# First version of a hand-synchronised raw Bass kernel: context-5 convolution with batch norm, 13-wide neighbourhood attention, and a top-2-of-8 expert FFN

A Trainium2 kernel in raw Bass, reviewed for correctness before it was run.

## The reference

~~~python
import numpy as np
import jax
import jax.numpy as jnp
def _softmax(x, axis=-1):
    return jax.nn.softmax(x, axis=axis)
def _gelu(x):
    return jax.nn.gelu(x, approximate=True)
def _silu(x):
    return jax.nn.silu(x)
def _sigmoid(x):
    return jax.nn.sigmoid(x)
def _layernorm(x, axis=-1, eps=1e-05):
    m = jnp.mean(x, axis=axis, keepdims=True)
    v = jnp.var(x, axis=axis, keepdims=True)
    return (x - m) / jnp.sqrt(v + eps)
def _scatter_add(tgt, idx, src, axis=0):
    return tgt.at[idx].add(src)
def _segment_sum(src, seg, n):
    return jax.ops.segment_sum(src, seg, n)
kernel_name = 'mk_audio_tower_d1_tok_audfeat512_r4_aff45f'
def setup_inputs(seed: int=0):
    np.random.seed(seed)
    _w = jnp.asarray
    def _rec_inputs():
        import jax
        import jax.numpy as jnp
        _rk = jax.random.key(seed)
        x = 3.78913e-05 + 1.00016 * jax.random.normal(jax.random.fold_in(_rk, 1), (32, 256, 64), jnp.float32)
        return x
    x = _rec_inputs()
    def _L0_tok_setup():
        import jax, jax.numpy as jnp
        import numpy as np
        CONTEXT = 5
        DILATION = 1
        EPS = 1e-05
        key = jax.random.key(seed)
        k1, k2, k3 = jax.random.split(key, 3)
        B, T, D, O = (64, 500, 64, 128)
        x = jax.random.normal(k1, (B, T, D), dtype=jnp.float32)
        K = D * CONTEXT
        W = jax.random.normal(k2, (O, K), dtype=jnp.float32) / np.sqrt(K).astype(np.float32)
        b = jax.random.normal(k3, (O,), dtype=jnp.float32) * 0.01
        gamma = jnp.ones((O,), dtype=jnp.float32)
        beta = jnp.zeros((O,), dtype=jnp.float32)
        return {'x': x, 'W': W, 'b': b, 'gamma': gamma, 'beta': beta}
    _L0_tok_all = _L0_tok_setup()
    _L0_tok_in = {k: v for k, v in _L0_tok_all.items() if k in ('W', 'b', 'gamma', 'beta')}
    del _L0_tok_all
    def _L0_attn_setup():
        import jax, jax.numpy as jnp
        import numpy as np
        NUM_HEADS = 16
        KERNEL_SIZE = 13
        key = jax.random.key(seed)
        ks = jax.random.split(key, 6)
        B, L, C = (4, 1024, 128)
        H, K = (NUM_HEADS, KERNEL_SIZE)
        x = jax.random.normal(ks[0], (B, L, C), dtype=jnp.float32)
        qkv_w = jax.random.normal(ks[1], (C, 3 * C), dtype=jnp.float32) * 0.02
        qkv_b = jnp.zeros((3 * C,), dtype=jnp.float32)
        rpb = jax.random.normal(ks[2], (H, 2 * K - 1), dtype=jnp.float32) * 0.02
        proj_w = jax.random.normal(ks[3], (C, C), dtype=jnp.float32) * 0.02
        proj_b = jnp.zeros((C,), dtype=jnp.float32)
        return {'x': x, 'qkv_w': qkv_w, 'qkv_b': qkv_b, 'rpb': rpb, 'proj_w': proj_w, 'proj_b': proj_b}
    _L0_attn_all = _L0_attn_setup()
    _L0_attn_in = {k: v for k, v in _L0_attn_all.items() if k in ('qkv_w', 'qkv_b', 'rpb', 'proj_w', 'proj_b')}
    del _L0_attn_all
    def _L0_ffn_setup():
        import jax, jax.numpy as jnp
        import numpy as np
        NUM_EXPERTS = 8
        TOP_K = 2
        HIDDEN = 128
        INTERMEDIATE = 512
        BATCH, SEQ = (8, 512)
        key = jax.random.key(seed)
        ks = jax.random.split(key, 7)
        s_in = 1.0 / np.sqrt(HIDDEN)
        s_mid = 1.0 / np.sqrt(INTERMEDIATE)
        return {'x': jax.random.normal(ks[0], (BATCH, SEQ, HIDDEN), jnp.float32), 'Wg': jax.random.normal(ks[1], (HIDDEN, NUM_EXPERTS), jnp.float32) * s_in, 'bg': jnp.zeros((NUM_EXPERTS,), jnp.float32), 'W1': jax.random.normal(ks[2], (NUM_EXPERTS, HIDDEN, INTERMEDIATE), jnp.float32) * s_in, 'b1': jnp.zeros((NUM_EXPERTS, INTERMEDIATE), jnp.float32), 'W2': jax.random.normal(ks[3], (NUM_EXPERTS, INTERMEDIATE, HIDDEN), jnp.float32) * s_mid, 'b2': jnp.zeros((NUM_EXPERTS, HIDDEN), jnp.float32)}
    _L0_ffn_all = _L0_ffn_setup()
    _L0_ffn_in = {k: v for k, v in _L0_ffn_all.items() if k in ('Wg', 'bg', 'W1', 'b1', 'W2', 'b2')}
    del _L0_ffn_all
    return {'x': x, 'L0_tok_W': _L0_tok_in['W'], 'L0_tok_b': _L0_tok_in['b'], 'L0_tok_gamma': _L0_tok_in['gamma'], 'L0_tok_beta': _L0_tok_in['beta'], 'L0_attn_qkv_w': _L0_attn_in['qkv_w'], 'L0_attn_qkv_b': _L0_attn_in['qkv_b'], 'L0_attn_rpb': _L0_attn_in['rpb'], 'L0_attn_proj_w': _L0_attn_in['proj_w'], 'L0_attn_proj_b': _L0_attn_in['proj_b'], 'L0_ffn_Wg': _L0_ffn_in['Wg'], 'L0_ffn_bg': _L0_ffn_in['bg'], 'L0_ffn_W1': _L0_ffn_in['W1'], 'L0_ffn_b1': _L0_ffn_in['b1'], 'L0_ffn_W2': _L0_ffn_in['W2'], 'L0_ffn_b2': _L0_ffn_in['b2']}
def reference(x, L0_tok_W, L0_tok_b, L0_tok_gamma, L0_tok_beta, L0_attn_qkv_w, L0_attn_qkv_b, L0_attn_rpb, L0_attn_proj_w, L0_attn_proj_b, L0_ffn_Wg, L0_ffn_bg, L0_ffn_W1, L0_ffn_b1, L0_ffn_W2, L0_ffn_b2):
    import jax
    import jax.numpy as jnp
    def _L0_tok_ref(x, W, b, gamma, beta):
        import jax, jax.numpy as jnp
        import numpy as np
        CONTEXT = 5
        DILATION = 1
        EPS = 1e-05
        B, T, D = x.shape
        new_T = T - DILATION * (CONTEXT - 1)
        win = jnp.concatenate([x[:, i * DILATION:i * DILATION + new_T, :] for i in range(CONTEXT)], axis=-1)
        y = jnp.einsum('btk,ok->bto', win, W) + b
        y = jax.nn.relu(y)
        mean = jnp.mean(y, axis=(0, 1))
        var = jnp.mean(jnp.square(y - mean), axis=(0, 1))
        y = (y - mean) * jax.lax.rsqrt(var + EPS) * gamma + beta
        return y
    def _L0_attn_ref(x, qkv_w, qkv_b, rpb, proj_w, proj_b):
        import jax, jax.numpy as jnp
        import numpy as np
        NUM_HEADS = 16
        KERNEL_SIZE = 13
        B, L, C = x.shape
        H, K = (NUM_HEADS, KERNEL_SIZE)
        hd = C // H
        scale = hd ** (-0.5)
        kh = K // 2
        qkv = (x @ qkv_w + qkv_b).reshape(B, L, 3, H, hd).transpose(2, 0, 3, 1, 4)
        q, k, v = (qkv[0] * scale, qkv[1], qkv[2])
        pos = jnp.arange(L)
        ni = jnp.clip(pos - kh, 0, L - K)
        idx = ni[:, None] + jnp.arange(K)[None, :]
        rpb_idx = (ni - pos + (K - 1))[:, None] + jnp.arange(K)[None, :]
        k_win = k[:, :, idx, :]
        v_win = v[:, :, idx, :]
        attn = jnp.einsum('bhld,bhlkd->bhlk', q, k_win) + rpb[:, rpb_idx][None]
        attn = jax.nn.softmax(attn, axis=-1)
        out = jnp.einsum('bhlk,bhlkd->bhld', attn, v_win)
        out = out.transpose(0, 2, 1, 3).reshape(B, L, C)
        return out @ proj_w + proj_b
    def _L0_ffn_ref(x, Wg, bg, W1, b1, W2, b2):
        import jax, jax.numpy as jnp
        import numpy as np
        NUM_EXPERTS = 8
        TOP_K = 2
        HIDDEN = 128
        INTERMEDIATE = 512
        BATCH, SEQ = (8, 512)
        B, S, H = x.shape
        xf = x.reshape(B * S, H)
        logits = xf @ Wg + bg
        probs = jax.nn.softmax(logits, axis=-1)
        _, top_idx = jax.lax.top_k(probs, TOP_K)
        mask = jnp.any(top_idx[:, :, None] == jnp.arange(NUM_EXPERTS)[None, None, :], axis=1)
        comb = probs * mask.astype(probs.dtype)
        out = jnp.zeros_like(xf)
        for e in range(NUM_EXPERTS):
            h = jax.nn.gelu(xf @ W1[e] + b1[e])
            y = h @ W2[e] + b2[e]
            out = out + comb[:, e:e + 1] * y
        return out.reshape(B, S, H)
    h = _L0_tok_ref(x, L0_tok_W, L0_tok_b, L0_tok_gamma, L0_tok_beta)
    h = h + _L0_attn_ref(_layernorm(h, axis=-1), L0_attn_qkv_w, L0_attn_qkv_b, L0_attn_rpb, L0_attn_proj_w, L0_attn_proj_b)
    h = h + _L0_ffn_ref(_layernorm(h, axis=-1), L0_ffn_Wg, L0_ffn_bg, L0_ffn_W1, L0_ffn_b1, L0_ffn_W2, L0_ffn_b2)
    return h
_drawn_inputs = setup_inputs
def setup_inputs(seed=0):
    import zlib
    import numpy as np
    out = dict(_drawn_inputs(seed))
    spreads = {'L0_tok_gamma': (1.0, 0.2),
     'L0_tok_beta': (0.0, 0.1),
     'L0_attn_qkv_b': (0.0, 0.1),
     'L0_attn_proj_b': (0.0, 0.1),
     'L0_ffn_bg': (0.0, 0.1),
     'L0_ffn_b1': (0.0, 0.294),
     'L0_ffn_b2': (0.0, 0.1)}
    factors = {'L0_tok_b': 4.67, 'L0_attn_rpb': 64.0}
    for name, (base, spread) in spreads.items():
        noise = np.random.default_rng([zlib.crc32(name.encode()), seed]).standard_normal(out[name].shape)
        drawn = base * np.exp(spread * noise) if base else spread * noise
        out[name] = jnp.asarray(drawn.astype(out[name].dtype))
    for name, factor in factors.items():
        out[name] = (out[name] * factor).astype(out[name].dtype)
    return out
~~~

## The kernel

A first version; none has passed the check yet.

The kernel keeps all 8064 tokens on chip and works through them in 16 chunks of 504. It runs the tap convolution with batch norm, then a four-stage pipeline of layer norm, QKV, windowed attention and projection, then the gate and the experts. Head sums and probability broadcasts become matmuls against 0/1 matrices, with probabilities scaled by 16384 and split into two fp16 parts. Large buffers are shared between phases (`pv = chan`, `zc = xnT`, `hid = qk`, expert weights behind `hid`), and the cross-engine edges are ordered by counting semaphores.

~~~python
import concourse.bass as bass
from concourse import mybir
from concourse.alu_op_type import AluOpType as ALU
from contextlib import ExitStack
F32 = mybir.dt.float32
F16 = mybir.dt.float16
ACT = mybir.ActivationFunctionType
AX = mybir.AxisListType
B, S, D = 32, 256, 64
TAPS = 5
L = S - TAPS + 1
C = 128
NTOK = B * L
HEADS, HD = 16, 8
KS = 13
HALF = KS // 2
NE, FF = 8, 512
FC = FF // C
EPS = 1e-5
QSCALE = float(HD) ** -0.5
CB = 2
CT = CB * L
NC = B // CB
TT = 126
TPC = CT // TT
NT = NC * TPC
SUB = 63
NG = CT // SUB
JA = 8
JB = KS - JA
SPB = L // SUB
PSCALE = 16384.0
ROWS = {0: 0, SPB: 1, SPB - 1: 2, 2 * SPB - 1: 3}
for _g in range(NG):
    if _g not in ROWS:
        ROWS[_g] = len(ROWS)
def view(t, parts, offset, *dims, part0=0):
    row = 1
    for n in t.shape[1:]:
        row *= n
    return bass.AP(tensor=t[:].tensor, offset=offset + part0 * row, ap=[[row, parts], *[list(d) for d in dims]])
def tower(nc, x, tok_W, tok_b, tok_gamma, tok_beta, qkv_w, qkv_b, rpb, proj_w, proj_b,
          Wg, bg, W1, b1, W2, b2, out):
    ctx = ExitStack()
    with ctx:
        def sb(name, shape, dt=F32):
            return ctx.enter_context(nc.sbuf_tensor(name, shape, dt))
        def sem(name):
            return ctx.enter_context(nc.semaphore(name))
        ident = sb("ident", [128, 128])
        head_window = sb("head_window", [128, 240])
        head_expand = sb("head_expand", [128, NG, 128], F16)
        rel_bias = sb("rel_bias", [128, 2 * KS - 1])
        bias = sb("bias", [128, KS, SUB])
        w_nat = sb("w_nat", [C, TAPS * D])
        w_tap = sb("w_tap", [128, 3, C])
        qkv_sb = sb("qkv_sb", [C, 3 * C])
        proj_sb = sb("proj_sb", [C, C])
        wg_sb = sb("wg_sb", [C, NE])
        bg_sb = sb("bg_sb", [TT, NE])
        b1_sb = sb("b1_sb", [C, NE, FC])
        b2_sb = sb("b2_sb", [TT, NE, C])
        cols = sb("cols", [C, 8])
        tok_b_c, gamma_c, beta_c, proj_b_c = (cols[:, i:i + 1] for i in range(4))
        qkv_b_c = cols[:, 4:7]
        qb_c = cols[:, 7:8]
        chan = sb("chan", [C, NTOK])
        tokens = sb("tokens", [TT, NT, C])
        ln_stats = sb("ln_stats", [TT, NT, 6])
        ln_a = sb("ln_a", [TT, NT])
        ln_b = sb("ln_b", [TT, NT])
        ln_c = sb("ln_c", [TT, NT])
        rstd = sb("rstd", [TT, NT])
        nmr = sb("nmr", [TT, NT])
        bn_st = sb("bn_st", [C, NC, 6])
        bn_mv = sb("bn_mv", [C, 2])
        bn_w = sb("bn_w", [C, 4])
        xin = [sb(f"xin{i}", [128, 4, 2 * D]) for i in range(4)]
        xT = [sb(f"xT{i}", [128, CB * S]) for i in range(2)]
        xn = [sb(f"xn{i}", [TT, TPC, C]) for i in range(2)]
        xnT = [sb(f"xnT{i}", [C, CT]) for i in range(2)]
        zc = xnT
        q = [sb(f"q{i}", [C, CT]) for i in range(2)]
        k = [sb(f"k{i}", [C, CT]) for i in range(2)]
        v = [sb(f"v{i}", [C, CT]) for i in range(2)]
        qk = [sb(f"qk{i}", [C, KS, CT]) for i in range(2)]
        pv = chan
        ysum = sb("ysum", [TT, 2, FF])
        w1_sb = view(qk[0], C, FC * CT, [FF, NE], [1, FF])
        w2_sb = view(qk[1], C, FC * CT, [FF, NE], [C, FC], [1, C])
        sc = sb("sc", [128, KS, SUB])
        ex = sb("ex", [128, KS, SUB])
        mx = sb("mx", [128, SUB])
        sm = sb("sm", [128, SUB])
        rs = sb("rs", [128, SUB])
        p_hi = sb("p_hi", [128, KS, SUB], F16)
        p_lo = sb("p_lo", [128, KS, SUB], F16)
        oT = sb("oT", [C, CT])
        gate = sb("gate", [TT, NT, NE])
        gA = sb("gA", [TT, NT, NE])
        gB = sb("gB", [TT, NT, NE])
        gC = sb("gC", [TT, NT, NE])
        expert_rank = sb("expert_rank", [TT, NE])
        hid = qk
        bank = [ctx.enter_context(nc.psum_tensor(f"bank{i}", [128, 512], F32)) for i in range(8)]
        s_par = sem("s_par")
        s_w = sem("s_w")
        s_experts = sem("s_experts")
        s_const = sem("s_const")
        s_wT = sem("s_wT")
        s_wtap = sem("s_wtap")
        s_bias = sem("s_bias")
        s_xin = [sem(f"s_xin{i}") for i in range(4)]
        s_xtail = sem("s_xtail")
        s_xTp = sem("s_xTp")
        s_xT = sem("s_xT")
        s_conv = sem("s_conv")
        s_relu = sem("s_relu")
        s_bnst = sem("s_bnst")
        s_bn = sem("s_bn")
        s_bnsq = sem("s_bnsq")
        s_zc = sem("s_zc")
        s_zT = sem("s_zT")
        s_tok = sem("s_tok")
        s_lnst = sem("s_lnst")
        s_ln = sem("s_ln")
        s_lnsq = sem("s_lnsq")
        s_xn = sem("s_xn")
        s_xnTp = sem("s_xnTp")
        s_xnT = sem("s_xnT")
        s_qkvp = sem("s_qkvp")
        s_qkv = sem("s_qkv")
        s_qk = sem("s_qk")
        s_score = sem("s_score")
        s_sc = sem("s_sc")
        s_exp = sem("s_exp")
        s_hi = sem("s_hi")
        s_px = sem("s_px")
        s_pv = sem("s_pv")
        s_proj = sem("s_proj")
        s_oT = sem("s_oT")
        s_oback = sem("s_oback")
        s_res = sem("s_res")
        s_attn = sem("s_attn")
        s_g = sem("s_g")
        s_gexp = sem("s_gexp")
        s_gxn = sem("s_gxn")
        s_gT = sem("s_gT")
        s_gxT = sem("s_gxT")
        s_gall = sem("s_gall")
        s_lg = sem("s_lg")
        s_lgs = sem("s_lgs")
        s_h = sem("s_h")
        s_gelu = sem("s_gelu")
        s_y = sem("s_y")
        s_yb = sem("s_yb")
        s_acc = sem("s_acc")
        s_out = sem("s_out")
        block = ctx.enter_context(nc.Block())
        def wait(eng, semaphore, value):
            if isinstance(value, int) and value <= 0:
                return
            eng.wait_ge(semaphore, value)
        def valid(c):
            return not isinstance(c, int) or 0 <= c < NC
        def pairs(engine, body):
            body(0, 0)
            body(1, 1)
            with engine.Fori(1, NC // 2) as p:
                for par in range(2):
                    body(2 * p + par, par)
        def over_chunks(engine, body):
            def fixed(c):
                body(c, c % 2, lambda d: 0 <= c + d < NC)
            for c in range(-3, 2):
                fixed(c)
            with engine.Fori(1, (NC - 4) // 2) as p:
                for par in range(2):
                    body(2 * p + par, par, lambda d: True)
            for c in range(NC - 4, NC + 1):
                fixed(c)
        def tile_rows(t, c):
            return t[:, bass.ds(c * TPC, TPC), :]
        def chan_cols(c):
            return chan[:, bass.ds(c * CT, CT)]
        x_flat = x.rearrange("b s d -> (b s) d")
        out_flat = out.rearrange("b t c -> (b t) c")
        N_PAR = 9
        SMS = 7
        LN_STEPS = 7
        N_BIAS = NG
        @block.sync
        def _(sp):
            def load_x(c, buf, tiles=4):
                sp.dma_start(xin[buf][:, 0:tiles, :],
                             bass.AP(tensor=x.tensor, offset=c * CB * S * D, ap=[[D, 128], [128 * D, tiles], [1, 2 * D]])
                             ).then_inc(s_xin[buf], 16)
            sp.dma_start(w_nat[:, :], tok_W).then_inc(s_w, 16)
            for c in range(4):
                load_x(c, c)
            for i, vec in enumerate((tok_b, tok_gamma, tok_beta, proj_b)):
                sp.dma_start(cols[:, i:i + 1], vec.rearrange("(p a) -> p a", a=1)).then_inc(s_par, 16)
            sp.dma_start(qkv_b_c, qkv_b.rearrange("(a p) -> p a", p=C), allow_slow_non_contiguous=True).then_inc(s_par, 16)
            sp.dma_start(qkv_sb[:, :], qkv_w).then_inc(s_par, 16)
            sp.dma_start(proj_sb[:, :], proj_w).then_inc(s_par, 16)
            sp.dma_start(wg_sb[:, :], Wg).then_inc(s_par, 16)
            sp.dma_start(bg_sb[:, :], bg.partition_broadcast(TT)).then_inc(s_par, 16)
            for r in range(NG):
                sp.dma_start(rel_bias[16 * r:16 * r + 16, :], rpb).then_inc(s_bias, 16)
            with nc.sync.Fori(1, NC // 4 - 1) as p:
                for u in range(4):
                    c = 4 * p + u
                    sp.wait_ge(s_xTp, c - 3)
                    load_x(c, u)
            for u in range(4):
                c = NC - 4 + u
                sp.wait_ge(s_xTp, c - 3)
                if c == NC - 1:
                    row = B * S - 128
                    sp.dma_start(xin[u][0:127, 3, :], bass.AP(tensor=x.tensor, offset=row * D, ap=[[D, 127], [1, 2 * D]])
                                 ).then_inc(s_xtail, 16)
                    sp.dma_start(xin[u][127:128, 3, 0:D], x_flat[B * S - 1:B * S, :]).then_inc(s_xtail, 16)
                    sp.wait_ge(s_xtail, 32)
                load_x(c, u, 3 if c == NC - 1 else 4)
            sp.wait_ge(s_attn, NC)
            sp.dma_start(w1_sb[:, :, :], W1.rearrange("e c f -> c e f")).then_inc(s_experts, 16)
            sp.dma_start(w2_sb[:, :, :, :], W2.rearrange("e (i f) c -> f e i c", f=C)).then_inc(s_experts, 16)
            sp.dma_start(b1_sb[:, :, :], b1.rearrange("e (i f) -> f e i", f=C), allow_slow_non_contiguous=True).then_inc(s_experts, 16)
            sp.dma_start(b2_sb[:, :, :], b2.partition_broadcast(TT)).then_inc(s_experts, 16)
            with nc.sync.Fori(0, NC) as c:
                sp.wait_ge(s_acc, NE * c + NE)
                sp.dma_start(out_flat[bass.ds(c * CT, CT), :].rearrange("(k p) c -> p k c", p=TT),
                             tile_rows(tokens, c)).then_inc(s_out, 16)
            sp.wait_ge(s_out, 16 * NC)
        @block.gpsimd
        def _(pool):
            pool.memset(ident[:, :], 0.0).then_inc(s_const, 1)
            pool.memset(head_window[:, :], 0.0).then_inc(s_const, 1)
            pool.memset(head_expand[:, :, :], 0.0).then_inc(s_const, 1)
            pool.wait_ge(s_const, 3)
            pool.affine_select(out=ident[:, :], in_=ident[:, :], compare_op=ALU.not_equal, fill=1.0,
                               base=0, pattern=[[-1, 128]], channel_multiplier=1).then_inc(s_const, 1)
            pool.memset(head_window[:, 112:128], 1.0).then_inc(s_const, 1)
            pool.affine_select(out=head_expand[:, :, :], in_=head_expand[:, :, :], compare_op=ALU.not_equal,
                               fill=1.0, base=0, pattern=[[-16, NG], [-1, HEADS], [0, HD]],
                               channel_multiplier=1).then_inc(s_const, 1)
            pool.wait_ge(s_const, 6)
            pool.affine_select(out=head_window[:, 112:128], in_=head_window[:, 112:128], compare_op=ALU.is_ge,
                               fill=0.0, base=0, pattern=[[-HD, HEADS]], channel_multiplier=1).then_inc(s_const, 1)
            pool.wait_ge(s_const, 7)
            pool.affine_select(out=head_window[:, 112:128], in_=head_window[:, 112:128], compare_op=ALU.is_ge,
                               fill=0.0, base=HD - 1, pattern=[[HD, HEADS]], channel_multiplier=-1).then_inc(s_const, 1)
            pool.iota(expert_rank[:, :], pattern=[[-1, NE]], base=NE, channel_multiplier=0,
                      allow_small_or_imprecise_dtypes=True).then_inc(s_const, 1)
            def keep_input(c, par):
                pool.wait_ge(s_gxT, c + 1)
                nc.gpsimd.tensor_copy(chan_cols(c), xnT[par][:, :]).then_inc(s_gall, 1)
            pairs(nc.gpsimd, keep_input)
        @block.tensor
        def _(pe):
            pe.wait_ge(s_w, 16)
            pe.wait_ge(s_const, 4)
            nc.tensor.transpose(bank[7][:, 0:128], w_nat[:, 0:128], ident[:, :])
            nc.tensor.transpose(bank[7][:, 128:256], w_nat[:, 128:256], ident[:, :])
            nc.tensor.transpose(bank[7][0:64, 256:384], w_nat[:, 256:320], ident[:, :]).then_inc(s_wT, 1)
            pe.wait_ge(s_wtap, 1)
            def frames(c, buf, par):
                wait(pe, s_xT, c - 1)
                for t in range(4):
                    ins = nc.tensor.transpose(bank[par][:, 128 * t:128 * t + 128], xin[buf][:, t, :], ident[:, :])
                ins.then_inc(s_xTp, 1)
            def conv(c, par):
                pe.wait_ge(s_xT, c + 1)
                wait(pe, s_relu, c - 1)
                acc = bank[2 + par][:, 0:CT].rearrange("o (b t) -> o b t", b=CB)
                xv = xT[par][:, :].rearrange("p (b s) -> p b s", b=CB)
                nc.tensor.matmul(acc, w_tap[:, 0, :], xv[:, :, 0:L], start=True, stop=False)
                nc.tensor.matmul(acc, w_tap[:, 1, :], xv[:, :, 2:2 + L], start=False, stop=False)
                nc.tensor.matmul(acc, w_tap[0:64, 2, :], xv[0:64, :, 4:4 + L], start=False, stop=True
                                 ).then_inc(s_conv, 1)
            pe.wait_ge(s_xin[0], 16)
            frames(0, 0, 0)
            for c in range(1, 4):
                pe.wait_ge(s_xin[c], 16)
                frames(c, c, c % 2)
                conv(c - 1, (c - 1) % 2)
            with nc.tensor.Fori(1, NC // 4) as p:
                for u in range(4):
                    c = 4 * p + u
                    pe.wait_ge(s_xin[u], 16 * p + 16)
                    frames(c, u, u % 2)
                    conv(c - 1, (u - 1) % 2)
            conv(NC - 1, (NC - 1) % 2)
            def tiles(c, par):
                pe.wait_ge(s_zc, c + 1)
                wait(pe, s_tok, c - 1)
                for t in range(TPC):
                    ins = nc.tensor.transpose(bank[par][0:TT, C * t:C * t + C],
                                              zc[par][:, TT * t:TT * t + TT], ident[:, :])
                ins.then_inc(s_zT, 1)
            pairs(nc.tensor, tiles)
            def transposes(c, par):
                pe.wait_ge(s_xn, c + 1)
                wait(pe, s_res, c - 3)
                for t in range(TPC):
                    ins = nc.tensor.transpose(bank[0][:, TT * t:TT * t + TT], xn[par][:, t, :], ident[0:TT, 0:TT])
                ins.then_inc(s_xnTp, 1)
            def qkv(c, par):
                pe.wait_ge(s_xnT, c + 1)
                wait(pe, s_oT, c - 2)
                for i, b in enumerate((1, 0, 1)):
                    if i == 2:
                        pe.wait_ge(s_qkv, 3 * c + 1)
                    nc.tensor.matmul(bank[b][:, 0:CT], qkv_sb[:, C * i:C * i + C], xnT[par][:, :],
                                     start=True, stop=True).then_inc(s_qkvp, 1)
            def scores(c, par):
                pe.wait_ge(s_qk, c + 1)
                wait(pe, s_sc, SMS * (c - 1) + 1)
                for j0, nj, b in ((0, JA, 2), (JA, JB, 3)):
                    for g in range(NG):
                        col = 112 - 16 * ROWS[g]
                        ins = nc.tensor.matmul(bank[b][:, 0:nj * SUB].rearrange("p (j n) -> p j n", j=nj),
                                               head_window[:, col:col + 128],
                                               qk[par][:, j0:j0 + nj, SUB * g:SUB * g + SUB],
                                               start=(g == 0), stop=(g == NG - 1))
                ins.then_inc(s_score, 1)
            def spread(c):
                pe.wait_ge(s_hi, c + 1)
                pe.wait_ge(s_sc, SMS * c + SMS)
                for g in range(NG):
                    wait(pe, s_pv, NG * c + g - 1)
                    for j0, nj, b in ((0, JA, 4), (JA, JB, 5)):
                        dst = bank[b + 2 * (g % 2)][:, 0:nj * SUB]
                        lhsT = head_expand[:, ROWS[g], :]
                        nc.tensor.matmul(dst, lhsT, p_hi[:, j0:j0 + nj, :].rearrange("p j n -> p (j n)"),
                                         start=True, stop=False)
                        ins = nc.tensor.matmul(dst, lhsT, p_lo[:, j0:j0 + nj, :].rearrange("p j n -> p (j n)"),
                                               start=False, stop=True)
                    ins.then_inc(s_px, 1)
            def project(c):
                pe.wait_ge(s_pv, NG * c + NG)
                if valid(c + 2):
                    pe.wait_ge(s_qkv, 3 * (c + 2) + 3)
                wait(pe, s_oT, c)
                for j in range(KS):
                    ins = nc.tensor.matmul(bank[1][:, 0:CT], proj_sb[:, :], pv[:, CT * j:CT * j + CT],
                                           start=(j == 0), stop=(j == KS - 1))
                ins.then_inc(s_proj, 1)
            def back(c):
                pe.wait_ge(s_oT, c + 1)
                if valid(c + 3):
                    pe.wait_ge(s_qkv, 3 * (c + 3) + 2)
                else:
                    wait(pe, s_res, c)
                for t in range(TPC):
                    ins = nc.tensor.transpose(bank[0][0:TT, C * t:C * t + C], oT[:, TT * t:TT * t + TT], ident[:, :])
                ins.then_inc(s_oback, 1)
            def attention(c, par, inside):
                if inside(2):
                    transposes(c + 2, par)
                if inside(0):
                    spread(c)
                if inside(2):
                    qkv(c + 2, par)
                if inside(-1):
                    back(c - 1)
                if inside(1):
                    scores(c + 1, 1 - par)
                if inside(0):
                    project(c)
            pe.wait_ge(s_const, 8)
            over_chunks(nc.tensor, attention)
            def gate_logits(c, par):
                pe.wait_ge(s_gxn, c + 1)
                wait(pe, s_gxT, c - 1)
                for t in range(TPC):
                    ins = nc.tensor.transpose(bank[par][:, TT * t:TT * t + TT], xn[par][:, t, :],
                                              ident[0:TT, 0:TT])
                ins.then_inc(s_gT, 1)
                pe.wait_ge(s_gxT, c + 1)
                wait(pe, s_lgs, c - 1)
                for t in range(TPC):
                    ins = nc.tensor.matmul(bank[2 + par][0:TT, NE * t:NE * t + NE],
                                           xnT[par][:, TT * t:TT * t + TT], wg_sb[:, :], start=True, stop=True)
                ins.then_inc(s_lg, 1)
            pairs(nc.tensor, gate_logits)
            pe.wait_ge(s_experts, 64)
            pe.wait_ge(s_gall, NC)
            pe.wait_ge(s_lgs, NC)
            def hidden(c, e):
                for i in range(FC):
                    wait(pe, s_gelu, FC * (NE * c + e - 1) + i + 1)
                    nc.tensor.matmul(bank[i][:, 0:CT], view(qk[0], C, FC * CT + FF * e + C * i, [1, C]), chan_cols(c),
                                     start=True, stop=True).then_inc(s_h, 1)
            def outer(c, e):
                pe.wait_ge(s_gelu, FC * (NE * c + e + 1))
                wait(pe, s_yb, NE * c + e - 1)
                for t in range(TPC):
                    for i in range(FC):
                        ins = nc.tensor.matmul(bank[4 + e % 2][0:TT, C * t:C * t + C],
                                               hid[e % 2][:, i, TT * t:TT * t + TT], view(qk[1], C, FC * CT + FF * e + C * i, [1, C]),
                                               start=(i == 0), stop=(i == FC - 1))
                ins.then_inc(s_y, 1)
            def experts(c):
                hidden(c, 0)
                for e in range(1, NE):
                    hidden(c, e)
                    outer(c, e - 1)
                outer(c, NE - 1)
            experts(0)
            with nc.tensor.Fori(1, NC) as c:
                experts(c)
        @block.scalar
        def _(act):
            act.wait_ge(s_wT, 1)
            nc.scalar.copy(w_tap[:, 0:2, :].rearrange("p a o -> p (a o)"), bank[7][:, 0:256])
            nc.scalar.copy(w_tap[0:64, 2, :], bank[7][0:64, 256:384]).then_inc(s_wtap, 1)
            def keep_frames(c, par):
                act.wait_ge(s_xTp, c + 1)
                wait(act, s_conv, c - 1)
                nc.scalar.copy(xT[par][:, :], bank[par][:, :]).then_inc(s_xT, 1)
            def relu(c, par):
                act.wait_ge(s_conv, c + 1)
                nc.scalar.activation(chan_cols(c), bank[2 + par][:, 0:CT], ACT.Relu, bias=tok_b_c
                                     ).then_inc(s_relu, 1)
            act.wait_ge(s_par, 16 * N_PAR)
            keep_frames(0, 0)
            for c in range(1, 4):
                keep_frames(c, c % 2)
                relu(c - 1, (c - 1) % 2)
            with nc.scalar.Fori(1, NC // 4) as p:
                for u in range(4):
                    c = 4 * p + u
                    keep_frames(c, u % 2)
                    relu(c - 1, (u - 1) % 2)
            relu(NC - 1, (NC - 1) % 2)
            act.wait_ge(s_bn, 2)
            nc.scalar.activation(bn_w[:, 1:2], bn_w[:, 0:1], ACT.Sqrt).then_inc(s_bnsq, 1)
            def keep_tiles(c, par):
                act.wait_ge(s_zT, c + 1)
                nc.scalar.copy(tile_rows(tokens, c), bank[par][0:TT, :].rearrange("p (t c) -> p t c", t=TPC)
                               ).then_inc(s_tok, 1)
            pairs(nc.scalar, keep_tiles)
            act.wait_ge(s_ln, LN_STEPS)
            nc.scalar.activation(ln_c[:, :], ln_b[:, :], ACT.Sqrt).then_inc(s_lnsq, 1)
            def normalise(c, par, signal):
                for t in range(TPC):
                    i = c * TPC + t
                    ins = nc.scalar.activation(xn[par][:, t, :], view_tile(i), ACT.Identity,
                                               bias=nmr[:, bass.ds(i, 1)], scale=rstd[:, bass.ds(i, 1)])
                ins.then_inc(signal, 1)
            def view_tile(i):
                return tokens[:, bass.ds(i, 1), :].rearrange("p a c -> p (a c)")
            def attention(c, par, inside):
                if inside(-1):
                    act.wait_ge(s_proj, c)
                    wait(act, s_oback, c - 1)
                    nc.scalar.activation(oT[:, :], bank[1][:, 0:CT], ACT.Identity, bias=proj_b_c,
                                         scale=1.0 / PSCALE).then_inc(s_oT, 1)
                if inside(2):
                    act.wait_ge(s_xnTp, c + 3)
                    wait(act, s_qkvp, 3 * (c + 1))
                    nc.scalar.copy(xnT[par][:, :], bank[0][:, 0:CT]).then_inc(s_xnT, 1)
                    for i, (dst, b) in enumerate(((q, 1), (k, 0), (v, 1))):
                        act.wait_ge(s_qkvp, 3 * (c + 2) + i + 1)
                        if i == 0:
                            wait(act, s_qk, c + 1)
                        if i == 2:
                            wait(act, s_pv, NG * (c + 1))
                        nc.scalar.activation(dst[par][:, :], bank[b][:, 0:CT], ACT.Identity,
                                             bias=qb_c if i == 0 else qkv_b_c[:, i:i + 1],
                                             scale=QSCALE if i == 0 else 1.0).then_inc(s_qkv, 1)
                if inside(3):
                    wait(act, s_xnTp, c + 2)
                    normalise(c + 3, 1 - par, s_xn)
                if inside(1):
                    act.wait_ge(s_sc, SMS * (c + 1) + 3)
                    nc.scalar.activation(ex[:, :, :], sc[:, :, :], ACT.Exp).then_inc(s_exp, 1)
                    act.wait_ge(s_sc, SMS * (c + 1) + 6)
                    wait(act, s_px, NG * (c + 1))
                    nc.scalar.copy(p_hi[:, :, :], sc[:, :, :]).then_inc(s_hi, 1)
            act.wait_ge(s_ln, LN_STEPS + 2)
            act.wait_ge(s_tok, NC)
            over_chunks(nc.scalar, attention)
            act.wait_ge(s_ln, 2 * LN_STEPS + 2)
            nc.scalar.activation(ln_c[:, :], ln_b[:, :], ACT.Sqrt).then_inc(s_lnsq, 1)
            act.wait_ge(s_ln, 2 * LN_STEPS + 4)
            def gate_input(c, par):
                wait(act, s_gT, c - 1)
                normalise(c, par, s_gxn)
            pairs(nc.scalar, gate_input)
            act.wait_ge(s_g, 2)
            nc.scalar.activation(gA[:, :, :], gate[:, :, :], ACT.Exp).then_inc(s_gexp, 1)
            act.wait_ge(s_experts, 64)
            def experts(c):
                for e in range(NE):
                    wait(act, s_y, NE * c + e - 1)
                    for i in range(FC):
                        act.wait_ge(s_h, FC * NE * c + FC * e + i + 1)
                        nc.scalar.activation(hid[e % 2][:, i, :], bank[i][:, 0:CT],
                                             ACT.Gelu_apprx_tanh, bias=b1_sb[:, e, i:i + 1]).then_inc(s_gelu, 1)
            experts(0)
            with nc.scalar.Fori(1, NC) as c:
                experts(c)
        @block.vector
        def _(dve):
            V = nc.vector
            dve.wait_ge(s_bias, 16 * N_BIAS)
            dve.wait_ge(s_par, 16 * N_PAR)
            V.tensor_copy(bias[:, :, :], view(rel_bias, 128, HALF, [1, KS], [0, SUB])).then_inc(s_bn, 1)
            V.tensor_scalar(qb_c, cols[:, 4:5], QSCALE, None, ALU.mult)
            dve.wait_ge(s_bn, 1)
            for n in range(HALF):
                V.tensor_copy(bias[0:32, :, n], rel_bias[0:32, KS - 1 - n:2 * KS - 1 - n])
                V.tensor_copy(bias[32:64, :, SUB - HALF + n], rel_bias[32:64, HALF - 1 - n:HALF - 1 - n + KS])
            def stats(c):
                dve.wait_ge(s_relu, c + 1)
                V.bn_stats(bn_st[:, bass.ds(c, 1), :].rearrange("p a s -> p (a s)"), chan_cols(c)).then_inc(s_bnst, 1)
            stats(0)
            with V.Fori(1, NC - 1) as c:
                stats(c)
            stats(NC - 1)
            dve.wait_ge(s_bnst, NC)
            V.bn_aggr(bn_mv[:, :], bn_st[:, :, :].rearrange("p a s -> p (a s)")).then_inc(s_bnst, 1)
            dve.wait_ge(s_bnst, NC + 1)
            V.tensor_scalar(bn_w[:, 0:1], bn_mv[:, 1:2], EPS, None, ALU.add).then_inc(s_bn, 1)
            dve.wait_ge(s_bnsq, 1)
            V.reciprocal(bn_w[:, 2:3], bn_w[:, 1:2]).then_inc(s_bn, 1)
            dve.wait_ge(s_bn, 3)
            V.tensor_tensor(bn_w[:, 3:4], bn_w[:, 2:3], gamma_c, ALU.mult).then_inc(s_bn, 1)
            dve.wait_ge(s_bn, 4)
            V.tensor_tensor(bn_mv[:, 1:2], bn_mv[:, 0:1], bn_w[:, 3:4], ALU.mult).then_inc(s_bn, 1)
            dve.wait_ge(s_bn, 5)
            V.tensor_tensor(bn_w[:, 0:1], beta_c, bn_mv[:, 1:2], ALU.subtract).then_inc(s_bn, 1)
            dve.wait_ge(s_bn, 6)
            def affine(c, par):
                wait(dve, s_zT, c - 1)
                V.tensor_scalar(zc[par][:, :], chan_cols(c), bn_w[:, 3:4], bn_w[:, 0:1], ALU.mult, ALU.add
                                ).then_inc(s_zc, 1)
            def tile_stats(c):
                for t in range(TPC):
                    i = c * TPC + t
                    ins = V.bn_stats(ln_stats[:, bass.ds(i, 1), :].rearrange("p a s -> p (a s)"),
                                     tokens[:, bass.ds(i, 1), :].rearrange("p a c -> p (a c)"))
                return ins
            def normalise_channels(c, par):
                affine(c, par)
                if not isinstance(c, int) or c > 0:
                    dve.wait_ge(s_tok, c)
                    tile_stats(c - 1).then_inc(s_lnst, 1)
            pairs(V, normalise_channels)
            dve.wait_ge(s_tok, NC)
            tile_stats(NC - 1).then_inc(s_lnst, 1)
            def layer_norm(base, sqrts):
                n = [base]
                def step(ins):
                    n[0] += 1
                    ins.then_inc(s_ln, 1)
                    dve.wait_ge(s_ln, n[0])
                me, ve, mo, vo = (ln_stats[:, :, i] for i in (1, 2, 4, 5))
                step(V.tensor_tensor(ln_a[:, :], me, mo, ALU.subtract))
                step(V.tensor_tensor(ln_b[:, :], ve, vo, ALU.add))
                step(V.tensor_tensor(ln_c[:, :], me, mo, ALU.add))
                step(V.tensor_tensor(ln_a[:, :], ln_a[:, :], ln_a[:, :], ALU.mult))
                step(V.tensor_scalar(ln_b[:, :], ln_b[:, :], 1.0 / C, EPS, ALU.mult, ALU.add))
                step(V.scalar_tensor_tensor(ln_b[:, :], ln_a[:, :], 0.25, ln_b[:, :], ALU.mult, ALU.add))
                step(V.tensor_scalar(ln_a[:, :], ln_c[:, :], -0.5, None, ALU.mult))
                dve.wait_ge(s_lnsq, sqrts)
                step(V.reciprocal(rstd[:, :], ln_c[:, :]))
                step(V.tensor_tensor(nmr[:, :], ln_a[:, :], rstd[:, :], ALU.mult))
            dve.wait_ge(s_lnst, NC)
            layer_norm(0, 1)
            def products(c, par):
                dve.wait_ge(s_qkv, 3 * c + 2)
                wait(dve, s_score, c - 1)
                for b in range(CB):
                    o = L * b
                    V.tensor_tensor(view(qk[par], C, o + HALF, [CT, KS], [1, L - 2 * HALF]),
                                    view(q[par], C, o + HALF, [0, KS], [1, L - 2 * HALF]),
                                    view(k[par], C, o, [1, KS], [1, L - 2 * HALF]), ALU.mult)
                    for t0, k0 in ((o, o), (o + L - HALF, o + L - KS)):
                        ins = V.tensor_tensor(view(qk[par], C, t0, [CT, KS], [1, HALF]),
                                              view(q[par], C, t0, [0, KS], [1, HALF]),
                                              view(k[par], C, k0, [1, KS], [0, HALF]), ALU.mult)
                ins.then_inc(s_qk, 1)
            def softmax(c):
                def step(ins, i):
                    ins.then_inc(s_sc, 1)
                    dve.wait_ge(s_sc, SMS * c + i)
                by_token = [1, SUB], [SUB, KS]
                rows = sc[:, :, :].rearrange("p j n -> p (j n)")
                bias_rows = bias[:, :, :].rearrange("p j n -> p (j n)")
                dve.wait_ge(s_score, c + 1)
                wait(dve, s_hi, c)
                V.tensor_tensor(rows[:, 0:JA * SUB], bank[2][:, 0:JA * SUB], bias_rows[:, 0:JA * SUB], ALU.add)
                step(V.tensor_tensor(rows[:, JA * SUB:], bank[3][:, 0:JB * SUB], bias_rows[:, JA * SUB:], ALU.add), 1)
                step(V.tensor_reduce(mx[:, :], view(sc, 128, 0, *by_token), AX.X, ALU.max), 2)
                step(V.tensor_tensor(sc[:, :, :], sc[:, :, :], view(mx, 128, 0, [0, KS], [1, SUB]), ALU.subtract), 3)
                dve.wait_ge(s_exp, c + 1)
                step(V.tensor_reduce(sm[:, :], view(ex, 128, 0, *by_token), AX.X, ALU.add), 4)
                step(V.reciprocal(rs[:, :], sm[:, :]), 5)
                step(V.scalar_tensor_tensor(sc[:, :, :], ex[:, :, :], PSCALE, view(rs, 128, 0, [0, KS], [1, SUB]),
                                            ALU.mult, ALU.mult), 6)
                dve.wait_ge(s_hi, c + 1)
                V.tensor_tensor(p_lo[:, :, :], sc[:, :, :], p_hi[:, :, :], ALU.subtract).then_inc(s_sc, 1)
            def weigh(c, par):
                wait(dve, s_proj, c)
                for g in range(NG):
                    dve.wait_ge(s_px, NG * c + g + 1)
                    s = g % SPB
                    o = SUB * g
                    lo = HALF if s == 0 else 0
                    hi = SUB - HALF if s == SPB - 1 else SUB
                    start = L * (g // SPB)
                    for j0, nj, b in ((0, JA, 4), (JA, JB, 5)):
                        b += 2 * (g % 2)
                        parts = [(lo, hi - lo, o + lo - HALF, 1)]
                        if s == 0:
                            parts.append((0, HALF, start, 0))
                        if s == SPB - 1:
                            parts.append((hi, HALF, start + L - KS, 0))
                        for n0, nn, v0, step in parts:
                            ins = V.tensor_tensor(view(pv, C, CT * j0 + o + n0, [CT, nj], [1, nn]),
                                                  view(bank[b], C, n0, [SUB, nj], [1, nn]),
                                                  view(v[par], C, v0 + j0, [1, nj], [step, nn]), ALU.mult)
                    ins.then_inc(s_pv, 1)
            def residual(c):
                dve.wait_ge(s_oback, c + 1)
                V.tensor_tensor(tile_rows(tokens, c), bank[0][0:TT, :].rearrange("p (t c) -> p t c", t=TPC),
                                tile_rows(tokens, c), ALU.add).then_inc(s_res, 1)
                dve.wait_ge(s_res, c + 1)
                tile_stats(c).then_inc(s_attn, 1)
            def attention(c, par, inside):
                if inside(0):
                    weigh(c, par)
                if inside(-1):
                    residual(c - 1)
                if inside(2):
                    products(c + 2, par)
                if inside(1):
                    softmax(c + 1)
            over_chunks(V, attention)
            dve.wait_ge(s_attn, NC)
            layer_norm(LN_STEPS + 2, 2)
            def gate_tiles(c, par):
                dve.wait_ge(s_gT, c + 1)
                wait(dve, s_lg, c - 1)
                wait(dve, s_gall, c - 1)
                V.tensor_copy(xnT[par][:, :], bank[par][:, 0:CT]).then_inc(s_gxT, 1)
                dve.wait_ge(s_lg, c + 1)
                V.tensor_tensor(tile_rows(gate, c),
                                bank[2 + par][0:TT, 0:TPC * NE].rearrange("p (t e) -> p t e", t=TPC),
                                view(bg_sb, TT, 0, [0, TPC], [1, NE]), ALU.add).then_inc(s_lgs, 1)
            pairs(V, gate_tiles)
            n = [0]
            def step(ins):
                n[0] += 1
                ins.then_inc(s_g, 1)
                dve.wait_ge(s_g, n[0])
            def per_tile(t):
                return view(t, TT, 0, [1, NT], [0, NE])
            rank = view(expert_rank, TT, 0, [0, NT], [1, NE])
            dve.wait_ge(s_lgs, NC)
            step(V.tensor_reduce(ln_a[:, :], gate[:, :, :], AX.X, ALU.max))
            step(V.tensor_tensor(gate[:, :, :], gate[:, :, :], per_tile(ln_a), ALU.subtract))
            dve.wait_ge(s_gexp, 1)
            step(V.tensor_reduce(ln_b[:, :], gA[:, :, :], AX.X, ALU.add))
            step(V.reciprocal(ln_c[:, :], ln_b[:, :]))
            step(V.tensor_tensor(gA[:, :, :], gA[:, :, :], per_tile(ln_c), ALU.mult))
            def largest(values, hot):
                step(V.tensor_reduce(ln_a[:, :], values[:, :, :], AX.X, ALU.max))
                step(V.tensor_tensor(hot[:, :, :], values[:, :, :], per_tile(ln_a), ALU.is_equal))
                step(V.tensor_tensor(hot[:, :, :], hot[:, :, :], rank, ALU.mult))
                step(V.tensor_reduce(ln_a[:, :], hot[:, :, :], AX.X, ALU.max))
                step(V.tensor_tensor(hot[:, :, :], rank, per_tile(ln_a), ALU.is_equal))
            largest(gA, gate)
            step(V.scalar_tensor_tensor(gB[:, :, :], gate[:, :, :], -2.0, gA[:, :, :], ALU.mult, ALU.add))
            largest(gB, gC)
            step(V.tensor_tensor(gate[:, :, :], gate[:, :, :], gC[:, :, :], ALU.add))
            step(V.tensor_tensor(gate[:, :, :], gate[:, :, :], gA[:, :, :], ALU.mult))
            def experts(c):
                for e in range(NE):
                    y = view(ysum, TT, (e % 2) * FF, [C, TPC], [1, C])
                    dve.wait_ge(s_y, NE * c + e + 1)
                    V.tensor_tensor(y, bank[4 + e % 2][0:TT, :].rearrange("p (t c) -> p t c", t=TPC),
                                    view(b2_sb, TT, C * e, [0, TPC], [1, C]), ALU.add).then_inc(s_yb, 1)
                    dve.wait_ge(s_yb, NE * c + e + 1)
                    wait(dve, s_acc, NE * c + e)
                    for t in range(TPC):
                        i = c * TPC + t
                        row = tokens[:, bass.ds(i, 1), :].rearrange("p a c -> p (a c)")
                        ins = V.scalar_tensor_tensor(row, view(ysum, TT, (e % 2) * FF + C * t, [1, C]),
                                                     gate[:, bass.ds(i, 1), e], row, ALU.mult, ALU.add)
                    ins.then_inc(s_acc, 1)
            experts(0)
            with V.Fori(1, NC) as c:
                experts(c)
_INS = ["x", "L0_tok_W", "L0_tok_b", "L0_tok_gamma", "L0_tok_beta", "L0_attn_qkv_w", "L0_attn_qkv_b",
        "L0_attn_rpb", "L0_attn_proj_w", "L0_attn_proj_b", "L0_ffn_Wg", "L0_ffn_bg", "L0_ffn_W1", "L0_ffn_b1",
        "L0_ffn_W2", "L0_ffn_b2"]
def kernel(**inputs):
    import numpy as _np
    import concourse.bacc as _bacc
    from concourse import mybir as _mybir
    from concourse.bass_utils import run_bass_kernel_spmd as _run
    nc = _bacc.Bacc("TRN2", target_bir_lowering=False, num_devices=1)
    arrays, args = {}, []
    for name in _INS:
        a = _np.ascontiguousarray(inputs[name])
        arrays[f"in_{name}_dram"] = a
        args.append(nc.dram_tensor(f"in_{name}_dram", a.shape, _mybir.dt.from_np(a.dtype), kind="ExternalInput").ap())
    out = nc.dram_tensor("out_dram", (B, L, C), F32, kind="ExternalOutput").ap()
    tower(nc, *args, out)
    r = _run(nc, [arrays], core_ids=[0])
    return r.results[0]["out_dram"]
~~~

## The check

The check is the build for the chip, then a run in the instruction-level simulator with its race detector on. The run must end, and the outputs must be finite and agree with the reference within bounds. The ways it can end:

A. it passes
B. a data race: two accesses to the same memory (SBUF, PSUM or DRAM) that nothing orders, a PSUM bank conflict among them
C. a semaphore race: a wait that different increments can meet, or an increment or clear that is not ordered with a wait and can change what the wait sees
D. deadlock or hang: instructions wait on each other for ever, whether the build finds the cycle, the simulator stops, or the run times out
E. NaN or inf turns up in an output or on the way
F. wrong values: finite, but they differ from the reference by more than the check allows
G. a read of memory that was never written or still holds another tile's data, or an access out of bounds
H. the build refuses the kernel: no space, an operand or instruction that the hardware rules do not allow, or a check of the builder such as low-precision accumulation
I. the chip stops the program with an error

## The review, before the run

**Space.** The SBUF tensors add up to about 194,200 bytes per partition, against roughly 208 KiB usable on trn2. The eight PSUM tensors are one bank each, and no output exceeds 512 fp32 columns. `w1_sb` and `w2_sb` occupy elements 2016 to 6111 of a 6552-element row, and `hid` uses 0 to 2015, so they do not overlap.

**Bank 0 in attention** is the busiest resource. In trip c it holds `transposes(c+2)`, then K of chunk c+2, then `back(c-1)`.
- `transposes` waits `s_res >= c-1`, so `residual(c-2)` has read the bank.
- K is written after `s_xnT`.
- `back` waits `3 * (c + 3) + 2` in its own index, so K has drained. Past the last chunk it waits `s_res` instead.
- On the first trips, where `s_res` waits are skipped, `s_xn` covers the bank: ACT issues `normalise(c+3)` after draining K.

**Bank 1.** Q waits `s_oT >= c`, V waits for Q to drain, and `project` waits for V to drain and for the previous `oT`. On trips -1 and 0 the wait on `s_xnT` follows the earlier V copy in ACT order.

**Other banks.** Scores wait `SMS * (c - 1) + 1`, after both reads of banks 2 and 3. `spread` waits `NG * c + g - 1`, which is `weigh` of g-2, the last user of that bank pair; for g=0 this names g=6 of the previous chunk. In the expert phase, bank i waits on the previous expert's GELU i, and banks 4/5 wait on `s_yb`.

**SBUF reuse.**
- Q and K wait `s_qk >= c+1`; V waits `s_pv >= 8(c+1)`.
- `weigh` never waits directly for V. `s_px` follows `s_hi`, and ACT issues `p_hi(c)` one trip after `v(c)`.
- `pv` waits `s_proj`. `p_hi` waits `s_px`, and `p_lo` inherits that through `s_hi`.
- Pool overwrites `chan` only after `s_gxT`, which follows `project(15)`.
- Expert weights load after `s_attn` reaches 16, behind all score reads.

**Same-engine hazards.** A Vector read after write needs a semaphore (Trainium skill, "VectorE: DVE Perf Modes"). Each `step` signals and waits; `s_res`, `s_yb` and `s_acc` do this for `tokens` and `ysum`. ACT waits `s_tok` before reading its own copies. The Pool constants wait at 3, 6 and 7.

**Counts.** `s_par` is 9×16, `s_bias` 8×16 and `s_experts` 4×16, each waited only at its total. `s_ln` reaches 7, 9, 16 and 18, matching ACT's waits. `over_chunks` runs -3..1, 2..11 and 12..16. Tracing trips -3 to 1 and 13 to 16 shows no circular wait.

**Bounds and unwritten data.** The last row's missing successor is split into two tail DMAs. The upper half of partition 127 keeps chunk 11's finite data, and the conv never uses it. PSUM reads cover only written columns.

**Indices.** The relative-bias offset is 6+j in the middle, 12-n+j at the head and 5-n+j at the tail; the code matches. `ROWS` puts groups 0 and 4 on partitions 0–31 and groups 3 and 7 on 32–63, where the edge biases are patched. K and V window starts equal the clipped `ni`.

**Accumulation.** `start=True` clears written-bits over the bank's touched quadrants (Trainium skill, "PSUM — Partial Sum Buffer"). The four groups in `outer` run one after another, so no open partial sum is lost.

**Numerics.** Scaled probabilities peak at 16384, inside fp16, and the residual restores precision. The variance formula is right if `bn_stats` fields 2 and 5 are count times variance. Ties resolve to the lowest expert, and the selected weights are not renormalised, as in the reference.

**Least trusted places.** The three-dimensional pattern in `affine_select` on `head_expand[:, :, :]`, whose view has two free dimensions, depends on what the builder accepts. The unsignalled `qb_c` and bias edits, and the iota awaited only through `s_gall`, rely on in-order completion within an engine.

Chances: A 0.66, B 0.08, C 0.02, D 0.03, E 0.02, F 0.07, G 0.02, H 0.09, I 0.01.

Forecast: A

## The result

The version passed the check.

## Why

The run passed with the race detector on. No earlier version and no run with a part left out is shown, so the account below is read from the code. Each slip named is not run.

**Bank 0 in the attention pipeline.** In trip c the Tensor engine writes it three times: `transposes(c+2)`, K of chunk c+2, then `back(c-1)`.
- The transposes wait `wait(pe, s_res, c - 3)` in their own index, so `residual(c-2)` has read the last output. They also wait `s_xn`, which ACT raises only after draining the previous K.
- K follows `pe.wait_ge(s_xnT, c + 1)`.
- `back` waits `pe.wait_ge(s_qkv, 3 * (c + 3) + 2)`, and the 2 names the K drain. With 1, only the Q drain from bank 1 would be proved, and `back` could overwrite K.

**Bank 1.** Q waits `s_oT`, V waits for the Q drain with `s_qkv, 3 * c + 1`, and `project` waits `3 * (c + 2) + 3`. From chunk 14 on there is no later V; `project(13)` has already waited for the one of chunk 15.

**Probabilities.** `spread` needs both halves. `s_hi` proves only the ACT write of `p_hi`. `p_lo` is the seventh `s_sc` increment, which `pe.wait_ge(s_sc, SMS * c + SMS)` names. A wait for `SMS * c + 6` would let the matmul read `p_lo` during its write. The next write of `p_lo` is held by `wait(act, s_px, NG * (c + 1))` ahead of `p_hi`, since DVE then waits `s_hi`.

**Bank pairs 4/5 and 6/7.** `wait(pe, s_pv, NG * c + g - 1)` names the `weigh` of group g-2, the last reader of the pair.

**Shared buffers.**
- `pv = chan`: DVE finishes reading `chan` in `affine` before it writes `pv`. Pool writes `chan` again only after `s_gxT`, which follows `s_gT`, a Tensor increment issued after `project(15)`.
- Expert weights land in `qk` after `sp.wait_ge(s_attn, NC)`. They start at element 2016, where `hid` ends.
- ACT overwrites `ln_c` with the square root only after `s_ln` reaches 7 (16 in the second norm), the step that read the old `ln_c`. A wait one lower would race with that read.

**Orders that run through another engine.** Tensor never waits `s_par`, yet reads `qkv_sb`, `proj_sb` and `wg_sb`. ACT waits the full `16 * N_PAR` before its first frame copy, and Tensor waits on ACT. `v` reaches `weigh` through ACT's order, `s_hi` and `s_px`. `qb_c` has no increment of its own and is covered by later DVE increments.

**DMA counts.** The nine parameter loads share `s_par`, waited only at 144. The two tail loads of the last chunk use `s_xtail`, and SP waits 32 before the remaining load raises `s_xin[3]`. That keeps `s_xin[3]` at 16 per chunk.

**Values.** The `ROWS` map puts the edge groups on partitions 0–63 in the two 32-row blocks that the bias edits address. The scale of 16384 is removed by `scale=1.0 / PSCALE`. The pass supports the reading of `bn_stats` fields 2 and 5 as count times variance; plain variances divided by 128 would have shrunk the variance term about 64-fold.

**Not settled.** The pass does not show that every wait is needed, nor how near the outputs came to the bounds. It does not show how close any routing decision was to a tie.

## On a chip

The Trainium skill page "ScalarE: Activation LUTs" gives the hardware's `Sqrt` and `Exp` as table fits that are not exact in fp32, and here `Sqrt` feeds the norms and `Exp` feeds the attention softmax and the gate. Whether a near-tie between experts would then fall the other way on a chip is not settled by a simulator pass. Speed is not shown at all.

## The review in hindsight

The forecast was right. What decided it was going through each bank and buffer by its last reader and naming the count that proves that read: bank 0 through `s_res`, `s_xnT` and `3 * (c + 3) + 2`, and the bank pairs through `NG * c + g - 1`, including the g=0 case that reaches back to the previous chunk. It also treated the first and last trips apart, where `wait` drops non-positive values and `valid` turns false.

The largest doubt outside a pass, 0.09 on H, was put on the three-dimensional pattern of the `head_expand` select. The build accepted it, and nothing printed above could have closed that beforehand.

The doubt about the unsignalled bias edits could have been narrowed. DVE later waits on its own increments, for example `dve.wait_ge(s_bnst, NC)`, long before `softmax` reads `bias`. What remains is only that DVE instructions finish in order. The variance formula was left as a condition on the `bn_stats` layout; the pass now supports it.

## What to carry to other kernels

When one PSUM bank serves several stages of a pipeline, list its writers in issue order and check that each wait's number names the last read before it, in the prologue and the last trips as well as in the loop. Where a consumer has no wait of its own on a load, follow the chain through the other engine and find the wait that closes it. Let several DMAs that are in flight together share a semaphore only if it is waited at their full total, since, as the Trainium skill's "DMA: Bandwidth & Descriptors" states, intermediate values do not say which bytes have landed.
